# A change to a kernel

A Trainium2 kernel in Tile. Each change is traced through the code before it is run; then its result is given, and at the end why.

## The inputs

The reference program's inputs, by name, type and shape:

~~~text
L0_attn_hidden_states: float32 [2, 512, 512]
L0_attn_Wq: float32 [4096, 512]
L0_attn_Wk: float32 [1024, 512]
L0_attn_Wv: float32 [1024, 512]
L0_attn_Wo: float32 [512, 4096]
L0_attn_Wg: float32 [4096, 512]
L0_attn_Win: float32 [32, 512]
L0_attn_dt_bias: float32 [32]
L0_attn_A_log_bias: float32 [32]
L0_attn_gnorm_w: float32 [128]
L0_ffn_weight: float32 [512, 512]
L0_ffn_wscale: float32 [512, 1]
L0_ffn_wbias: float32 [512, 1]
L0_c: float32 [2, 512]
L0_wmod: float32 [512, 3072]
L1_attn_wq: float32 [512, 512]
L1_attn_bq: float32 [512]
L1_attn_wk: float32 [512, 128]
L1_attn_bk: float32 [128]
L1_attn_wv: float32 [512, 128]
L1_attn_bv: float32 [128]
L1_ffn_W_res: float32 [16, 512]
L1_ffn_W_pre: float32 [4, 512]
L1_ffn_W_post: float32 [4, 512]
L1_ffn_H_res_base: float32 [4, 4]
L1_ffn_H_pre_base: float32 [4]
L1_ffn_H_post_base: float32 [4]
L1_ffn_gate: float32 [1]
L1_ffn_W_branch: float32 [128, 128]
L1_c: float32 [2, 512]
L1_wmod: float32 [512, 3072]
~~~

## The kernel

This version passes the check below. Parts that the changes do not touch are left out, as marked.

~~~python
from contextlib import ExitStack, contextmanager, nullcontext
import numpy as np
import concourse.bass as bass
import concourse.tile as tile
from concourse import mybir
from concourse._compat import with_exitstack
FP = mybir.dt.float32
FR = mybir.dt.float32r
W1 = 2
PT, OUT = 16, 1
S1, S2, MT, OT, OP = 3, 3, 2, 2, 2
QS = 6
HOLD = 33
UPS = 400, 400, 400, 400
RATES = None, None, None, None
HEAD = 16
UP = 400
RAW = 4
POP = 1
TWO, LAG0 = 0, 10
HL, RA, ZL, XC, XP = 0, 0, 100, 100, 1
UPO = 600
LASTUP = 1500
SPLIT0, SPLIT1 = 16, 16
AHEAD = 4
FIRST = 53
PER = 3
LATE, LATE1 = 2, 12
LAG = 10
AF = mybir.ActivationFunctionType
ALU = mybir.AluOpType
AX = mybir.AxisListType
PSUM = bass.MemoryType.PSUM
P = 128
B, L, HID = 2, 512, 512
NC = L // P
KC = HID // P
# ... lines 38 to 40 left out
NS, NITER = 4, 50
INV_TAU = 10.0
LN_EPS = 1e-5
RMS_EPS0 = 1e-5
RMS_EPS1 = 1.1920929e-07
SA, CA, GA, SB, CB, GB = range(6)
@with_exitstack
def tile_adaln(ctx: ExitStack, tc: tile.TileContext, a: dict, out: bass.AP):
    nc = tc.nc
    ck = ctx.enter_context(tc.tile_pool(name="ck", bufs=1))
    raws = ctx.enter_context(tc.tile_pool(name="raw", bufs=RAW))
    wts = ctx.enter_context(tc.tile_pool(name="w", bufs=1))
    small = ctx.enter_context(tc.tile_pool(name="small", bufs=4))
    wk = ctx.enter_context(tc.tile_pool(name="wk", bufs=2))
    dram = ctx.enter_context(tc.tile_pool(name="dram", bufs=1, space=bass.MemoryType.DRAM))
    psp = ctx.enter_context(tc.tile_pool(name="ps", bufs=2, space=PSUM))
    class Aligned:
        def __init__(self, pool):
            self.pool = pool
        def tile(self, shape, dt, **kw):
            whole = int(np.prod(shape[1:])) * 4 % 2048 == 0
            return self.pool.tile(shape, dt, **kw, **({"align_bytes": 2048} if whole else {}))
    ck, raws, wts, wk = Aligned(ck), Aligned(raws), Aligned(wts), Aligned(wk)
    table = nc.scalar.preload_act_table_set("natural_log_exp_and_others")
    def act(o, i, func, **kw):
        ins = nc.scalar.activation(o, i, func, **kw)
        tc.add_manual_dep(
            ins.ins, table.ins.name,
            mybir.DependencyInfo(mybir.DependencyClass.NoSync, mybir.DependencyReason.DATA),
            reason="the activation table",
        )
        return ins.ins
    room0 = ck.tile([P, 2048], FP, name="room0")
    used0 = [0]
    def keep(shape):
        m = int(np.prod(shape[1:]))
        t = room0[0:shape[0], used0[0]:used0[0] + m]
        used0[0] += m
        if len(shape) == 2:
            return t
        names = "abc"[:len(shape) - 1]
        return t.rearrange(
            f"p ({' '.join(names)}) -> p {' '.join(names)}", **{n: k for n, k in zip(names, shape[1:])}
        )
# ... lines 85 to 92 left out
    xres = ck.tile([P, B * NC, HID], FP, name="xres")
    x = [xres[:, tt, :] for tt in range(B * NC)]
    def rsqrt(dst, src, eps, scale=1.0):
        shp = [P, dst.shape[1]]
        v = small.tile(shp, FP, name="rs_v")
        nc.vector.tensor_scalar(v, src, scale, eps, ALU.mult, ALU.add)
        act(dst, v, AF.Ln)
        act(dst, dst, AF.Exp, scale=-0.5)
        t = small.tile(shp, FP, name="rs_t")
        nc.vector.scalar_tensor_tensor(t, dst, -0.5, dst, ALU.mult, ALU.mult)
        nc.vector.tensor_tensor(t, t, v, ALU.mult)
        nc.vector.scalar_tensor_tensor(dst, t, 1.5, dst, ALU.add, ALU.mult)
    half_ = keep([P, 2])
    nc.gpsimd.memset(half_, -0.5)
    def rsqrt_pool(dst, src, eps, scale=1.0):
        shp = [P, dst.shape[1]]
        v = small.tile(shp, FP, name="rs_v")
        nc.gpsimd.tensor_scalar(v, src, scale, eps, ALU.mult, ALU.add)
        nc.gpsimd.tensor_tensor(dst, v, half_[:, 0:shp[1]], ALU.pow)
# ... lines 112 to 115 left out
    def extra(k):
        traced = nc.cur_bb.bb.instructions
        n = len(traced)
        yield
        beside.setdefault(k, []).extend(traced[n:])
    past = set()
    def gated(k):
        for e, m in anchor.items():
            if e != "free" and m.name not in past:
                past.add(m.name)
                for i in beside.get(k, ()):
                    if m.engine == i.engine:
                        tc.add_manual_dep(m, i.name, order_only, reason="the work beside keeps its place")
    @contextmanager
    def behind():
        traced = nc.cur_bb.bb.instructions
        n = len(traced)
        yield
        for i in list(traced[n:]):
            for a_ in anchor.values():
                if a_.engine == i.engine:
                    tc.add_manual_dep(i, a_.name, order_only, reason="not before its phase")
    def temp(shape, dt, name, bufs=2):
        return wk.tile(shape, dt, name=name, bufs=bufs)
    def bank(shape, name, bufs=2):
        return psp.tile(shape, FP, name=name, bufs=bufs)
    def normalised(dst, src, root):
        mv = small.tile([P, 2], FP, name="mv")
        st = small.tile([P, 6], FP, name="bnst")
        nc.vector.bn_stats(st, src)
        nc.vector.bn_aggr(mv, st)
        rstd = small.tile([P, 1], FP, name="rstd")
        root(rstd, mv[:, 1:2], LN_EPS)
        nc.vector.tensor_scalar(dst, src, mv[:, 0:1], rstd, ALU.subtract, ALU.mult)
    hT = [[ck.tile([P, KC, L], FR, name=f"h{k}{b}", tag=f"h{k}{b}") for k in "hl"] for b in range(B)]
    def norm(src, root=rsqrt_pool):
        xn = temp([P, HID], FP, "xn")
        normalised(xn, src, root)
        return xn
    def modulated(b, c, xn, modT, k, also=None):
        cs = slice(c * P, (c + 1) * P)
        ps = bank([P, KC, P], "ps_tr")
        for kc in range(KC):
            nc.tensor.transpose(ps[:, kc, :], xn[:, kc * P:(kc + 1) * P], ident)
        ht = temp([P, KC, P], FP, "ht")
        for kc in range(KC):
            nc.scalar.activation(
                ht[:, kc, :], ps[:, kc, :], AF.Identity, bias=modT[:, k, kc, b:b + 1],
                scale=modT[:, k + 1, kc, b:b + 1],
            )
        hh, hl = hT[b]
        if also and not k:
            nc.vector.tensor_copy(hh[:, :, cs], ht)
        else:
            nc.scalar.copy(hh[:, :, cs], ht)
        nc.vector.tensor_tensor(hl[:, :, cs], ht, hh[:, :, cs].bitcast(FP), ALU.subtract)
        if also:
            also(cs, ht)
    def raw_tile(load):
        raw = raws.tile([P, KC * P], FP, name="raw")
        nc.sync.dma_start(out=raw, in_=load)
        return raw
    def split(tag, load, bufs=1, after=None):
        return halves(tag, raw_tile(load), bufs, after)
    def halves(tag, raw, bufs=1, after=None):
        hi = wts.tile([P, KC * P], FR, name=f"{tag}_h", bufs=bufs)
        lo = wts.tile([P, KC * P], FR, name=f"{tag}_l", bufs=bufs)
        cast = nc.scalar.copy(hi, raw).ins
        if after is not None:
            tc.add_manual_dep(cast, after.name, order_only, reason="not needed before")
        nc.gpsimd.tensor_tensor(lo, raw, hi.bitcast(FP), ALU.subtract)
        return hi, lo
    W = {}
    def load_stationary(n, g, hh):
        W[n, hh] = split(f"{n}{hh}", a[n][g, hh].rearrange("p k n -> p (k n)"))
    def load_gate(g):
        for kc in range(KC):
            W["wg", kc] = split(f"wg{kc}", a["wg0"][kc, g])
    def load_out(g, after=None):
        for hh in range(REP0):
            W["wo", hh] = split(f"wo{hh}", a["wo0"][g, hh], after=after)
    def passes(ps, terms):
        n = 3 * len(terms)
        i = 0
        for (lh, ll), (rh, rl) in terms:
            for l, r in ((lh, rh), (lh, rl), (ll, rh)):
                nc.tensor.matmul(ps, lhsT=l, rhs=r, start=i == 0, stop=i == n - 1)
                i += 1
    def silu_rows(n):
        t = keep([P, KC, 32])
        c = keep([P, KC, B])
        e = keep([P, KC, B])
        nc.vector.memset(t, 0.0)
        nc.sync.dma_start(out=c, in_=a[f"c{n}T"].rearrange("(k p) b -> p k b", p=P))
        nc.vector.tensor_scalar(e, c, -80.0, None, ALU.max)
        act(e, e, AF.Exp, scale=-1.0)
        nc.vector.tensor_scalar(e, e, 1.0, None, ALU.add)
        nc.vector.reciprocal(e, e)
        nc.vector.tensor_tensor(t[:, :, 0:B], c, e, ALU.mult)
        return t
    def columns(dst, rows, kinds):
        n = rows.shape[0]
        tp = bank([P, KC, n], "mtp")
        for kc in range(KC):
            nc.tensor.transpose(tp[:, kc, :], rows[:, kc * P:(kc + 1) * P], ident[0:n, 0:n])
        for i, (r, k) in enumerate(kinds):
            nc.vector.tensor_scalar(
                dst[:, k], tp[:, :, 32 * r:32 * r + B], 1.0 if k % 2 else 0.0, None, ALU.add
            )
    mrow = dram.tile([2, 6, B, HID], FP, name="mrow")
    modT = [keep([P, 4, KC, B]) for n in range(2)]
    def mod_load(n, kinds, kc):
        return [raw_tile(a[f"wmod{n}"][kc * P:(kc + 1) * P, r * HID:(r + 1) * HID]) for r in kinds]
    def mod_mm(ps, n, kc, ws, start, stop):
        for i, w in enumerate(ws):
            nc.tensor.matmul(ps[32 * i:32 * i + 32, :], lhsT=sc[n][:, kc, :], rhs=w, start=start, stop=stop)
    def mod_rest(n, rows):
        if n == 0:
            columns(modT[n], rows, ((0, 2), (1, 3)))
        else:
            columns(modT[n], rows[0:64], ((0, 2), (1, 3)))
            nc.vector.tensor_scalar(rows[32:64, :], rows[32:64, :], 1.0, None, ALU.add)
            for i, r in enumerate((SB, CB)):
                nc.sync.dma_start(out=mrow[n, r], in_=rows[32 * i:32 * i + B, :])
        gates = slice(64, P)
        sgn = temp([P, HID], FP, "msgn")
        nc.vector.tensor_scalar(sgn[gates], rows[gates], 0.0, 2.0, ALU.is_ge, ALU.mult)
        nc.vector.tensor_scalar(sgn[gates], sgn[gates], -1.0, None, ALU.add)
        ab = temp([P, HID], FP, "mab")
        nc.vector.scalar_tensor_tensor(ab[gates], rows[gates], -1.0, rows[gates], ALU.mult, ALU.max)
        nc.vector.scalar_tensor_tensor(ab[gates], ab[gates], 0.25, sgn[gates], ALU.max, ALU.mult)
        for i, r in ((2, GA), (3, GB)):
            nc.sync.dma_start(out=mrow[n, r], in_=ab[32 * i:32 * i + B, :])
    mod_jobs = [
        (n, kinds, kc)
        for n, kinds in ((0, (SB, CB, GA, GB)), (1, (SA, CA)), (1, (SB, CB, GA, GB)))
        for kc in range(KC)
    ]
    mod_now = {}
    def mod_piece(load):
        if mod_now.get("w"):
            n, kinds, kc = mod_now["job"]
            m = 32 * len(kinds)
            ps = bank([m, HID], "mps")
            mod_mm(ps, n, kc, mod_now.pop("w"), True, True)
            if kc == 0:
                mod_now["rows"] = ck.tile([P, HID], FP, name="mrows")
                nc.vector.tensor_copy(mod_now["rows"][0:m], ps)
            else:
                rows = mod_now["rows"]
                nc.vector.tensor_tensor(rows[0:m], rows[0:m], ps, ALU.add)
                if kc == KC - 1:
                    if len(kinds) == 2:
                        columns(modT[n], rows[0:m], ((0, 0), (1, 1)))
                    else:
                        mod_rest(n, rows)
        if load and mod_jobs:
            mod_now["job"] = job = mod_jobs.pop(0)
            mod_now["w"] = mod_load(*job)
    sh4 = [P, REP0, P]
    xin = []
    def load_x(b):
        for c in range(NC):
            t = wts.tile([P, HID], FP, name="xin", bufs=8)
            nc.sync.dma_start(out=t, in_=a["x"][(b * NC + c) * P:(b * NC + c + 1) * P, :])
            xin.append(t)
    load_x(0)
    sc = [silu_rows(0)]
    first = []
    for kc in range(KC):
        for i, r in enumerate((SA, CA)):
            w = wts.tile([P, HID], FP, name="wm", bufs=8)
            nc.sync.dma_start(out=w, in_=a["wmod0"][kc * P:(kc + 1) * P, r * HID:(r + 1) * HID])
            first.append(w)
    ident = keep([P, P])
    nc.sync.dma_start(out=ident, in_=a["c_ident"])
    win = keep([P, KC, H0])
    nc.sync.dma_start(out=win, in_=a["WinT"].rearrange("(k p) h -> p k h", p=P))
    dtb, alog = keep([P, 1]), keep([P, 1])
    for c in range(NC):
        nc.sync.dma_start(out=dtb[c * H0:(c + 1) * H0], in_=a["dt_bias"])
        nc.sync.dma_start(out=alog[c * H0:(c + 1) * H0], in_=a["A_log"])
    act(alog, alog, AF.Exp)
    gn = keep([P, 1])
    nc.sync.dma_start(out=gn, in_=a["gnorm"])
    rope = ck.tile([P, 2, L], FP, name="rope0")
    ps = bank([64, HID], "mps")
    for kc in range(KC):
        mod_mm(ps, 0, kc, first[2 * kc:2 * kc + 2], kc == 0, kc == KC - 1)
    rows = temp([64, HID], FP, "rows")
    nc.vector.tensor_copy(rows, ps)
    columns(modT[0], rows, ((0, 0), (1, 1)))
    gcol = keep([P, 3, NC, B * H0])
    ngc, dtc, wdc = gcol[:, 0], gcol[:, 1], gcol[:, 2]
    cdb = keep([P, NC, B * H0])
    g_dram = [dram.tile([NC * H0, P], FP, name=f"g_dram{b}") for b in range(B)]
    upto, all1 = temp([P, P], FP, "upto", 1), temp([P, P], FP, "all1", 1)
    nc.gpsimd.memset(all1, 1.0)
    nc.gpsimd.affine_select(
        out=upto, in_=all1, pattern=[[1, P]], compare_op=ALU.is_ge, fill=0.0, base=0, channel_multiplier=-1,
    )
    def decays(b):
        zps = psp.tile([P, P], FP, name="zps")
        def also(cs, ht):
            for kc in range(KC):
                nc.tensor.matmul(zps[cs.start // NC:cs.stop // NC], lhsT=win[:, kc, :], rhs=ht[:, kc, :], start=kc == 0, stop=kc == KC - 1)
        if b == 0:
            for c in range(NC):
                modulated(b, c, norm(xin[c], rsqrt), modT[0], 0, also=also)
        else:
            mv = small.tile([P, NC, 2], FP, name="mv4")
            rstd = small.tile([P, NC], FP, name="rstd4")
            for c in range(NC):
                st = small.tile([P, 6], FP, name="bnst")
                nc.vector.bn_stats(st, xin[NC + c])
                nc.vector.bn_aggr(mv[:, c, :], st)
            rsqrt(rstd, mv[:, :, 1], LN_EPS)
            for c in range(NC):
                xn = temp([P, HID], FP, "xn")
                nc.vector.tensor_scalar(xn, xin[NC + c], mv[:, c, 0:1], rstd[:, c:c + 1], ALU.subtract, ALU.mult)
                modulated(b, c, xn, modT[0], 0, also=also)
        row = lambda n: temp([P, P], FP, f"d_{n}")
        z, e, u, rest, dt = row("z"), row("e"), row("u"), row("rest"), row("dt")
        nc.vector.tensor_scalar(z, zps, dtb, None, ALU.add)
        nc.vector.scalar_tensor_tensor(e, z, -1.0, z, ALU.mult, ALU.min)
        act(e, e, AF.Exp)
        nc.vector.tensor_scalar(u, e, 1.0, None, ALU.add)
        nc.vector.scalar_tensor_tensor(rest, u, -1.0, e, ALU.add, ALU.subtract)
        act(dt, u, AF.Ln)
        act(u, dt, AF.Exp, scale=-1.0)
        nc.vector.tensor_tensor(rest, rest, u, ALU.mult)
        nc.vector.tensor_tensor(dt, dt, rest, ALU.subtract)
        nc.vector.scalar_tensor_tensor(dt, z, 0.0, dt, ALU.max, ALU.add)
        nc.vector.tensor_scalar(e, dt, alog, -1.0, ALU.mult, ALU.mult)
        tp = psp.tile([P, NC, H0], FP, name="gtp")
        tp2 = tp.rearrange("p c h -> p (c h)")
        nc.tensor.transpose(tp2, e, ident)
        gT = row("gT")
        nc.scalar.copy(gT, tp2)
        tp = psp.tile([P, NC, H0], FP, name="gtp")
        tp2 = tp.rearrange("p c h -> p (c h)")
        nc.tensor.matmul(tp2, lhsT=gT, rhs=upto, start=True, stop=True)
        G = row("G")
        nc.scalar.copy(G, tp2)
        nc.sync.dma_start(out=g_dram[b], in_=G)
        glast = G[:, P - 1:P]
        cd = small.tile([P, 1], FP, name="cd")
        act(cd, glast, AF.Exp)
        dg = row("cdg")
        nc.scalar.activation(dg, ident, AF.Copy, scale=cd)
        tp = psp.tile([P, NC, H0], FP, name="gtp")
        nc.tensor.matmul(tp.rearrange("p c h -> p (c h)"), lhsT=all1, rhs=dg, start=True, stop=True)
        nc.scalar.copy(cdb[:, :, b * H0:(b + 1) * H0], tp)
        nc.vector.tensor_scalar(e, G, glast, None, ALU.subtract)
        act(e, e, AF.Exp, scale=-1.0)
        anchor["decays"] = nc.vector.tensor_tensor(e, e, dt, ALU.mult).ins
        for k, src in enumerate((G, dt, e)):
            tp = psp.tile([P, NC, H0], FP, name="gtp")
            nc.tensor.transpose(tp.rearrange("p c h -> p (c h)"), src, ident)
            nc.scalar.activation(gcol[:, k, :, b * H0:(b + 1) * H0], tp, AF.Copy, scale=1.0 if k else -1.0)
    def hcol(b, kc):
        return hT[b][0][:, kc, :], hT[b][1][:, kc, :]
    def project(n, hh, b):
        hi, lo = W[n, hh]
        ps = bank([P, L], "pps")
        passes(ps, [((hi[:, kc * P:(kc + 1) * P], lo[:, kc * P:(kc + 1) * P]), hcol(b, kc)) for kc in range(KC)])
        return ps
    def apply_rope(dst, ps, late=False):
        rot = wk.tile([P, L], FP, name="rot", bufs=2)
        nc.vector.tensor_tensor(rot[0:64, :], ps[64:P, :], rope[64:P, 1, :], ALU.mult)
        nc.vector.tensor_tensor(rot[64:P, :], ps[0:64, :], rope[0:64, 1, :], ALU.mult)
        xc_ = wk.tile([P, L], FP, name="xcos", bufs=1)
        if late:
            nc.scalar.copy(xc_, ps)
            nc.gpsimd.tensor_tensor(xc_, xc_, rope[:, 0, :], ALU.mult)
        else:
            nc.vector.tensor_tensor(xc_, ps, rope[:, 0, :], ALU.mult)
        sp = lambda t: t.rearrange("p (c i) -> p c i", c=NC)
        nc.gpsimd.tensor_tensor(dst, sp(xc_), sp(rot), ALU.add)
    def exact(src, name, shape):
        hi = wk.tile(shape, FR, name=f"{name}h", bufs=2)
        lo = wk.tile(shape, FR, name=f"{name}l", bufs=2)
        nc.scalar.copy(hi, src)
        nc.vector.tensor_tensor(lo, src, hi.bitcast(FP), ALU.subtract)
        return hi, lo
    def token_major(src, name):
        t = wk.tile([P, NC, P], FP, name=name, bufs=2)
        tp = psp.tile([P, NC, P], FP, name="ttp")
        for c in range(NC):
            nc.tensor.transpose(tp[:, c, :], src[:, c, :], ident)
        nc.scalar.copy(t, tp)
        return t
    def keys_token_major(src):
        tp = psp.tile([P, NC, P], FP, name="ttp")
        for c in range(NC):
            nc.tensor.transpose(tp[:, c, :], src[:, c, :], ident)
        return exact(tp, "kt", [P, NC, P])
    def gate(b, c):
        ps = bank([P, REP0 * P], "gps")
        cs = slice(c * P, (c + 1) * P)
        passes(ps, [((hT[b][0][:, kc, cs], hT[b][1][:, kc, cs]), W["wg", kc]) for kc in range(KC)])
        s = wk.tile([P, REP0 * P], FP, name="sg", bufs=3)
        act(s, ps, AF.Exp, scale=-1.0)
        nc.vector.tensor_scalar(s, s, 3e38, None, ALU.min)
        act(s, s, AF.Ln, bias=1.0)
        act(s, s, AF.Exp, scale=-1.0)
        nc.vector.tensor_tensor(s, ps, s, ALU.mult)
        return s
    def scores(u):
        g, b, c = u["at"]
        r0 = b * H0 + g * REP0
        q, kT = u["q"], u["kT"]
        gb = wk.tile(sh4, FP, name="gb", bufs=2)
        h0 = g * REP0
        anchor["sp"] = nc.sync.dma_start(out=gb, in_=g_dram[b][c * H0 + h0:c * H0 + h0 + REP0].partition_broadcast(P)).ins
        dec = wk.tile(sh4, FP, name="dec", bufs=2)
        anchor["pool"] = nc.gpsimd.affine_select(
            out=dec, in_=gb, pattern=[[0, REP0], [1, P]], compare_op=ALU.is_ge, fill=-1e30,
            base=0, channel_multiplier=-1,
        ).ins
        for h in range(REP0):
            anchor["act"] = act(dec[:, h, :], dec[:, h, :], AF.Exp, bias=ngc[:, c, r0 + h:r0 + h + 1])
        sps = psp.tile(sh4, FP, name="sps", bufs=2)
        if "kh" in u:
            kh, kl = u["kh"]
            passes(sps, [((kh[:, c, :], kl[:, c, :]), exact(q[:, c], "q", sh4))])
        else:
            anchor["pe"] = nc.tensor.matmul(sps, lhsT=kT[:, c, :], rhs=q[:, c], start=True, stop=True).ins
        for h in range(REP0):
            anchor["dve"] = nc.vector.scalar_tensor_tensor(
                dec[:, h, :], sps[:, h, :], dtc[:, c, r0 + h:r0 + h + 1], dec[:, h, :], ALU.mult, ALU.mult
            ).ins
        u["pr"] = dec
        if c:
            u["qg"] = gb
            act(gb, gb, AF.Exp)
            nc.gpsimd.tensor_tensor(gb, gb, q[:, c], ALU.mult)
    def state(u, st):
        g, b, c = u["at"]
        r0 = b * H0 + g * REP0
        xw = wk.tile(sh4, FP, name="xw", bufs=2)
        nc.gpsimd.tensor_tensor(
            xw, u["v"][:, c, :].unsqueeze(1).to_broadcast(sh4),
            wdc[:, c, r0:r0 + REP0].unsqueeze(2).to_broadcast(sh4), ALU.mult,
        )
        cps = psp.tile(sh4, FP, name="cps", bufs=2)
        if type(u["kt"]) is tuple:
            kh, kl = u["kt"]
            passes(cps, [((kh[:, c, :], kl[:, c, :]), exact(xw, "xw", sh4))])
        else:
            nc.tensor.matmul(cps, lhsT=u["kt"][:, c, :], rhs=xw, start=True, stop=True)
        ns = wk.tile(sh4, FP, name="st", bufs=2)
        if c == 0:
            nc.scalar.copy(ns, cps)
        else:
            for h in range(REP0):
                nc.vector.scalar_tensor_tensor(
                    ns[:, h, :], st[:, h, :], cdb[:, c, r0 + h:r0 + h + 1], cps[:, h, :], ALU.mult, ALU.add
                )
        return ns
    def mix(u):
        g, b, c = u["at"]
        st, sg = u.get("st"), u["sg"]
        yps = psp.tile(sh4, FP, name="yps", bufs=2)
        for h in range(REP0):
            nc.tensor.matmul(yps[:, h, :], lhsT=u["pr"][:, h, :], rhs=u["v"][:, c, :], start=True, stop=not c)
            if c:
                nc.tensor.matmul(yps[:, h, :], lhsT=u["qg"][:, h, :], rhs=st[:, h, :], start=False, stop=True)
        ss = wk.tile([P, REP0], FP, name="ss")
        u["z"] = z = wk.tile(sh4, FP, name="z", bufs=2)
        for h in range(REP0):
            nc.scalar.activation(z[:, h, :], yps[:, h, :], AF.Square, accum_out=ss[:, h:h + 1])
        act(ss, ss, AF.Ln, bias=eps_r0, scale=1.0 / D0)
        act(ss, ss, AF.Exp, scale=-0.5)
        for h in range(REP0):
            nc.vector.scalar_tensor_tensor(
                z[:, h, :], yps[:, h, :], ss[:, h:h + 1], sg[:, h * P:(h + 1) * P], ALU.mult, ALU.mult
            )
    def turn(u):
        ztp = psp.tile(sh4, FP, name="ztp", bufs=2)
        for h in range(REP0):
            nc.tensor.transpose(ztp[:, h, :], u["z"][:, h, :], ident)
        u["zh"] = zh = wk.tile(sh4, FR, name="zh", bufs=2)
        u["zl"] = zl = wk.tile(sh4, FR, name="zl", bufs=2)
        if units.index(u) < ZL:
            nc.scalar.activation(zh, ztp, AF.Copy, scale=gn)
            nc.vector.scalar_tensor_tensor(zl, ztp, gn, zh.bitcast(FP), ALU.mult, ALU.subtract)
        else:
            nc.scalar.activation(u["z"], ztp, AF.Copy, scale=gn)
            nc.scalar.copy(zh, u["z"])
            nc.gpsimd.tensor_tensor(zl, u["z"], zh.bitcast(FP), ALU.subtract)
    def project_out(u):
        g, b, c = u["at"]
        zh, zl = u["zh"], u["zl"]
        ops = bank([P, HID], "ops")
        passes(ops, [((zh[:, h, :], zl[:, h, :]), W["wo", h]) for h in range(REP0)])
        t = b * NC + c
        if g == 0:
            nc.scalar.copy(x[t], ops)
        else:
            nc.vector.tensor_tensor(x[t], x[t], ops, ALU.add)
        if g == KV0 - 1:
            xin = raws.tile([P, HID], FP, name="raw")
            nc.sync.dma_start(out=xin, in_=a["x"][t * P:(t + 1) * P, :])
            ga = raws.tile([P, HID], FP, name="raw")
            nc.sync.dma_start(out=ga, in_=mrow[0, GA, b].partition_broadcast(P))
            nc.gpsimd.tensor_tensor(x[t], x[t], ga, ALU.mult)
            nc.gpsimd.tensor_tensor(x[t], x[t], xin, ALU.add)
    qbuf = [ck.tile([P, NC, REP0, P], FP, name=f"q{n}") for n in range(2)]
    def load_ffn(kc):
        w = raw_tile(a["ffwT"][kc * P:(kc + 1) * P, :])
        neg = temp([P, HID], FP, "neg", 1)
        nc.vector.tensor_scalar(neg, w, 0.0, None, ALU.is_lt)
        W["ffw", kc] = wts.tile([P, HID], FR, name=f"ffw{kc}", bufs=1)
        nc.vector.scalar_tensor_tensor(W["ffw", kc], w, 0.0, neg, ALU.is_gt, ALU.subtract)
    def load_ffn_rows(b):
        gb = raw_tile(mrow[0, GB, b].partition_broadcast(P))
        for n in ("wscale", "wbias"):
            W[n] = wts.tile([P, HID], FP, name=n, bufs=1)
            nc.sync.dma_start(out=W[n], in_=a[n].partition_broadcast(P))
            nc.gpsimd.tensor_tensor(W[n], W[n], gb, ALU.mult)
    def sum_h(cs, ht):
        h4 = temp([P, L], FP, "hsum", 1)
        nc.gpsimd.tensor_tensor(h4[:, 0:2 * P], ht[:, 0:2].rearrange("p k i -> p (k i)"), ht[:, 2:4].rearrange("p k i -> p (k i)"), ALU.add)
        nc.gpsimd.tensor_tensor(h4[:, 2 * P:3 * P], h4[:, 0:P], h4[:, P:2 * P], ALU.add)
        ps = bank([P, KC, P], "ps_tr")
        nc.tensor.matmul(ps[:, 0, 0:2], lhsT=h4[:, 2 * P:3 * P], rhs=ones2, start=True, stop=True)
        l1c["sum"] = small.tile([P, 1], FP, name="hsum1")
        nc.scalar.copy(l1c["sum"], ps[:, 0, 0:1])
# ... lines 545 to 558 left out
    q_dram = [dram.tile([H1, 32, L], FP, name=f"q_dram{b}") for b in range(B)]
    k_dram = [dram.tile([KV1, 32, L], FP, name=f"k_dram{b}") for b in range(B)]
    l1c = {}
    def load_l1(b):
        W["wk1", 0] = split("w1", a["wk1"].rearrange("p k n -> p (k n)"), W1)
        W["wv1", 0] = split("w1", a["wv1"].rearrange("p k n -> p (k n)"), W1)
    def load_rope1():
        l1c["rope"] = [temp([P, L], FP, f"rope1{k}", 1) for k in range(2)]
        for k in range(2):
            nc.sync.dma_start(out=l1c["rope"][k], in_=a["c_rope1"][:, k * L:(k + 1) * L])
        if "bias" not in l1c:
            l1c["bias"] = keep([P, 6])
            nc.sync.dma_start(out=l1c["bias"], in_=a["bias1"])
    def load_l1q(t):
        W["wq1", t] = split("w1", a["wq1"][t].rearrange("p k n -> p (k n)"), W1)
    def biased(n, t, i, b):
        raw = temp([P, L], FP, "raw1")
        nc.scalar.activation(raw, project(n, t, b), AF.Identity, bias=l1c["bias"][:, i:i + 1])
        return raw
# ... lines 578 to 590 left out
    v_dram = [dram.tile([P, L], FP, name=f"v_dram{b}") for b in range(B)]
    def project_kv(b):
        rope_halves("wk1", 0, 4, b, k_dram[b])
        nc.sync.dma_start(out=v_dram[b], in_=biased("wv1", 0, 5, b))
    def project_q(b, t):
        rope_halves("wq1", t, t, b, q_dram[b][8 * t:8 * t + 8])
    ends = [(KV0 - AHEAD) * B * NC + AHEAD * NC - NC + 1, KV0 * B * NC - NC + 1]
    def tail(n):
        if n % 8 in (3, 4, 5, 6) and n < 40:
            mod_piece(load=n % 8 < 6)
        for b in range(B):
# ... lines 602 to 617 left out
            if 1 <= c < NC + 1:
                modulated(b, c - 1, l1c["a", c - 1], modT[0], 2, also=sum_h)
                l1c["sums", c - 1] = l1c["sum"]
            if 2 <= c < NC + 2:
# ... lines 622 to 624 left out
            if 4 <= c < NC + 4:
                modulated(b, c - 4, l1c["b", c - 4], modT[1], 0)
            if c == 8:
                l1c["there", b] = True
                project_kv(b)
                project_q(b, 0)
# ... lines 631 to 633 left out
    Q = L // 2
    NQ = Q // P
    KS, KM = 96, 100
    ksd = {}
    holder = {}
    def layer1_keys(js=(0, 1)):
        for j in js:
            for s in range(2):
                ksd[j, s] = temp([P, L], FR, f"ks{j}{s}", 1)
                nc.gpsimd.memset(ksd[j, s].bitcast(FP)[0:KM], 0.0)
                nc.gpsimd.memset(ksd[j, s].bitcast(FP)[KS:KS + 2 + 2 * s], 1.0)
                if s:
                    nc.gpsimd.memset(ksd[j, s].bitcast(FP)[KS:KS + 2], 0.0)
# ... lines 647 to 649 left out
    def keys_of(s):
        d = {"q": qbuf[s % 2]}
        d["kT"] = wk.tile([P, NC, P], FP, name="kT", bufs=2)
        apply_rope(d["kT"], project("wk0", 0, steps[s][1]), s >= XC)
        if s < SPLIT0:
            d["kh"] = exact(d["kT"], "k", [P, NC, P])
        for u in units[s * NC:(s + 1) * NC]:
            u.update(d)
    def values_of(s):
        b = steps[s][1]
        kT = units[s * NC]["kT"]
        kt = keys_token_major(kT) if s < SPLIT1 else token_major(kT, "kt")
        vT = wk.tile([P, NC, P], FP, name="vT", bufs=1)
        nc.scalar.copy(vT.rearrange("p c i -> p (c i)"), project("wv0", 0, b))
        for u in units[s * NC:(s + 1) * NC]:
            u["kt"] = kt
        return vT
    def values_turned(s, vT):
        v = token_major(vT, "v")
        for u in units[s * NC:(s + 1) * NC]:
            u["v"] = v
    def query_of(s, hh):
        apply_rope(units[s * NC]["q"][:, :, hh, :], project("wq0", hh, steps[s][1]), s >= XC)
    def key_tile(i):
        return i % 2 if i < TWO else (i - TWO + 2) % 3
    def key_rows(i):
        j = key_tile(i)
        if j == 2 and (2, 0) not in ksd:
            layer1_keys((2,))
        return [ksd[j, s] for s in range(2)]
    def keys1(i):
        b, t = order[i]["b"], order[i]["t"]
        order[i]["ks"] = key_rows(i)
        holder[key_tile(i)] = i
        for s in range(2):
            for r, m in ((0, 32), (32, 16)):
                nc.sync.dma_start(
                    out=order[i]["ks"][s].bitcast(FP)[48 * s + r:48 * s + r + m], in_=k_dram[b][2 * t + s, 0:m]
                )
# ... lines 689 to 704 left out
    def values1(b):
        vT = temp([P, L], FP, "vT1")
        nc.sync.dma_start(out=vT, in_=v_dram[b])
        vps = psp.tile([P, NC, P], FP, name="vps1")
        for c in range(NC):
            nc.tensor.transpose(vps[:, c, :], vT[:, c * P:(c + 1) * P], ident)
        va[b] = [temp([P, 2, KV1, 32], FP, f"va{k}") for k in range(2)]
        for k in range(2):
# ... lines 713 to 718 left out
    def urgent(st):
        return tc.high_priority(LASTUP) if st is order[-1] else nullcontext()
    def maxima(st, k):
        with urgent(st):
            maxima_(st, k)
    def weigh(st, k):
        with urgent(st):
            weigh_(st, k)
    def finish(j):
        with urgent(quads[j]["st"]):
            finish_(j)
    def maxima_(st, k):
# ... lines 731 to 733 left out
        if j == 0:
            st["m"] = small.tile([P, NQ * 2, 2], FP, name="m")
        for qt in range(NQ):
            ps = psp.tile([P, L], FP, name="s1", bufs=S1)
            anchor["pe"] = nc.tensor.matmul(
                ps, lhsT=st["qs"][rp][0:KS, i, qt * P:(qt + 1) * P], rhs=st["ks"][s][0:KS],
                start=True, stop=True,
            ).ins
            anchor["dve"] = nc.vector.tensor_reduce(
                st["m"][:, 2 * qt + s, i:i + 1], ps, AX.X, ALU.max, negate=True
            ).ins
        if j == 3:
            m2 = small.tile([P, NQ * 2, 2, 2], FR, name="m2")
# ... lines 747 to 753 left out
            mt = psp.tile([8, Q], FP, name="mt", bufs=MT)
            for qt in range(NQ):
                nc.tensor.transpose(
                    mt[:, qt * P:(qt + 1) * P],
                    m2[:, 2 * qt:2 * qt + 2].bitcast(FP).rearrange("p a b c -> p (a b c)"), ident,
                )
            mm = temp([8, L], FR, "mm")[:, 0:Q]
            nc.scalar.copy(mm, mt)
            anchor["sp"] = nc.sync.dma_start(out=st["qs"][rp].bitcast(FP)[96:100], in_=mm.bitcast(FP)).ins
    def weigh_(st, k):
# ... lines 764 to 769 left out
        for i in range(2):
            ps = psp.tile([P, 2, Q], FP, name="s2", bufs=S2)
            for j in range(2):
                kt = 2 * kp + j
                nc.tensor.matmul(
                    ps[:, j, :], lhsT=st["ks"][s][0:KM, kt * P:(kt + 1) * P], rhs=st["qs"][rp][0:KM, i, :],
                    start=True, stop=True,
                )
            p = wts.tile([P, 2, Q], FP, name="pt", bufs=PT)
# ... lines 779 to 781 left out
    def outputs(j):
        qd = quads[j]
        st = qd["st"]
        op = psp.tile([P, 2, Q], FP, name="op", bufs=OP)[:, 0, :]
        first = None
        with tc.high_priority(LASTUP if st is order[-1] else UPO):
            for kt in range(NC):
                for r in (3, 0, 1, 2):
# ... lines 790 to 793 left out
                    if first is None:
                        first = mm
                        last_pt = qd["last"]
                        for m in (anchor["pe"], last_pt):
                            tc.add_manual_dep(mm, m.name, order_only, reason="behind the scores at hand")
                    else:
                        tc.add_manual_dep(mm, first.name, order_only, reason="one run of column tiles")
# ... lines 801 to 804 left out
    def finish_(j):
# ... lines 806 to 808 left out
        ot = psp.tile([P, NQ, REP0, 32], FP, name="ot", bufs=OT)
        for qt in range(NQ):
            nc.tensor.transpose(
                ot[:, qt].rearrange("p a b -> p (a b)"), qd["os"][:, qt * P:(qt + 1) * P], ident
            )
        rc = small.tile([P, NQ, REP0], FP, name="rc")
# ... lines 815 to 825 left out
    def load_gates1():
        nc.gpsimd.memset(gates1, 1.0)
        for b in range(B):
            ga = mrow[1, GA, b].rearrange("(t s w i d) -> s i d t w", t=4, s=2, w=2, i=2)
            for r in range(REP0):
                for w in range(2):
                    nc.sync.dma_start(
                        out=gates1[32 * r:32 * r + D1, b].rearrange("d (t w) -> d t w", w=2)[:, :, w],
                        in_=ga[r // 2, r % 2][:, :, w],
                    )
    def row_tiles(b, kinds):
        for r in kinds:
            t = wts.tile([P, HID], FP, name=f"row{r}", bufs=1 if r == GA else 2)
            nc.sync.dma_start(out=t, in_=mrow[1, r, b].partition_broadcast(P))
            rows1[b, r] = t
    l2c = {}
    cc24 = [keep([P, 48]) for b in range(B)]
    def weights24(b):
        if b == 0:
            l2c["room"] = ck.tile([P, 512], FP, name="room1")
# ... lines 846 to 848 left out
        for kc in range(KC):
            for i, k in enumerate((3, 2)):
                nc.gpsimd.tensor_scalar(
                    wb[:, kc, 24 * i:24 * i + 24], w24[:, kc, :], modT[1][:, k, kc, b:b + 1], None, ALU.mult
                )
        cps = psp.tile([P, 48], FP, name="lps")
# ... lines 855 to 860 left out
    def opening(S, last):
# ... lines 862 to 866 left out
        h = [ck.tile([P, HID], FP, name=f"h{b}{c0 + c}") for c in range(n)]
        ht = [t[:, k] for t in [wk.tile([P, 2, n * P], FP, name=f"ht1{k}", bufs=1) for k in range(2)] for k in range(2)]
        for kc in range(KC):
            ps = psp.tile([P, n * P], FP, name="hps")
            for c in range(n):
                nc.tensor.transpose(ps[:, c * P:(c + 1) * P], xs[c][:, kc * P:(kc + 1) * P], ident)
            nc.scalar.copy(ht[kc], ps)
        lps = psp.tile([P, n, 24], FP, name="lps")
# ... lines 875 to 880 left out
        lg = small.tile([P, n, 24], FP, name="lg")
        ss = small.tile([P, n], FP, name="ss_")
        sq = wts.tile([P, HID], FP, name="sq", bufs=2)
        mv = small.tile([P, n, 2], FP, name="mv4")
        rstd = small.tile([P, n], FP, name="rstd4")
        for c in range(n):
            st = small.tile([P, KC, 6], FP, name="bnst4")
# ... lines 888 to 904 left out
        rs = small.tile([P, n], FP, name="rs_")
# ... lines 906 to 911 left out
    def branch(S):
        n, h, lg = S["n"], S["h"], S["lg"]
        sm = small.tile([P, n, 2, NS], FP, name="sm")
        m8 = small.tile([P, n, 2], FP, name="m8")
# ... lines 916 to 918 left out
        tc.add_manual_dep(m, S["first"].name, order_only, reason="behind the chain's first iteration")
# ... lines 920 to 926 left out
        for c in range(n):
            xt = psp.tile([P, P], FP, name="xpt")
            for k in range(NS):
                dg = wts.tile([P, P], FP, name="dgx", bufs=2)
# ... lines 931 to 934 left out
            yp = psp.tile([P, P], FP, name="ybp")
            nc.tensor.matmul(yp, lhsT=xpT, rhs=wbr, start=True, stop=True)
            nc.scalar.copy(yb[:, c, :], yp)
            yield
# ... lines 939 to 942 left out
    def chain_room(n, last):
        room = temp([P, 512], FP, "sinkhorn", 4)
        used = [0]
        def carve(shape):
            m = int(np.prod(shape[1:]))
            t = room[:, used[0]:used[0] + m]
            used[0] += m
            if len(shape) == 4:
                return t.rearrange("p (c i j) -> p c i j", i=NS, j=shape[3])
            return t.rearrange("p (c i) -> p c i", i=NS)
        R = {k: carve([P, n, NS, NS]) for k in ("z", "t", "y", "K")}
# ... lines 954 to 957 left out
    def part(R, lo, hi):
        return {k: t[:, lo:hi] for k, t in R.items()}
# ... lines 960 to 984 left out
        def sums(dst, y):
            if last:
                nc.vector.tensor_reduce(dst, y, AX.X, ALU.add)
            else:
                h2 = R["pairs"]
                nc.gpsimd.tensor_tensor(h2, y[:, :, :, 0:2], y[:, :, :, 2:4], ALU.add)
                nc.gpsimd.tensor_tensor(dst, h2[:, :, :, 0], h2[:, :, :, 1], ALU.add)
# ... lines 992 to 1012 left out
    def result(S, R):
        hr, n = R["y"], S["n"]
        nc.vector.tensor_tensor(hr, R["K"], over(R["fa"]), ALU.mult)
        nc.vector.tensor_tensor(hr, hr, along(R["fb"]), ALU.mult)
        hrf = hr.rearrange("p c i j -> p c (i j)")
        for c in range(n):
            nc.vector.scalar_tensor_tensor(hrf[:, c, :], hrf[:, c, :], gt[:, 0:1], diag, ALU.mult, ALU.add)
        S["hr"] = hr
    def put(S, c, f, src, other):
        t = S["b"] * NC + S["c0"] + c
        nc.vector.tensor_tensor(f, src, rows1[S["b"], GB], ALU.mult)
        other.tensor_tensor(f, f, S["xs"][c], ALU.add)
        nc.sync.dma_start(out=out[t * P:(t + 1) * P, :], in_=f)
    def diagonal(dg, w):
        nc.scalar.activation(dg, ident, AF.Copy, scale=w)
    def branch_on_tensor(S, c):
        S["ps", c] = mps = psp.tile([P, NS, P], FP, name=f"mix{S['c0'] + c}", bufs=1)
        dg = wts.tile([P, NS + 1, P], FP, name="dg", bufs=2)
        for i in range(NS):
            diagonal(dg[:, i], S["sm"][:, c, 1, i:i + 1])
            nc.tensor.matmul(mps[:, i], lhsT=dg[:, i], rhs=S["yb"][:, c], start=i == 0, stop=False)
    def mixed_on_tensor(S, c, other):
# ... lines 1035 to 1040 left out
        for i in range(NS):
            dg = wts.tile([P, NS + 1, P], FP, name="dg", bufs=2)
# ... lines 1043 to 1049 left out
        f = wts.tile([P, NS * P], FP, name="fout", bufs=2)
        put(S, c, f, mps.rearrange("p i c -> p (i c)"), other)
        yield
    def branch_on_scalar(S, c):
        S["f", c] = f = wts.tile([P, NS, P], FP, name="foutb", bufs=1)
        for i in range(NS):
            nc.scalar.activation(f[:, i], S["yb"][:, c, :], AF.Copy, scale=S["sm"][:, c, 1, i:i + 1])
    def mixed_on_vector(S, c):
        f = S["f", c]
        hv = S["h"][c].rearrange("p (i c) -> p i c", i=NS)
        for i in range(NS):
            for j in range(NS):
                nc.vector.scalar_tensor_tensor(
                    f[:, i], hv[:, j], S["hr"][:, c, i, j:j + 1], f[:, i], ALU.mult, ALU.add
                )
            yield
        ff = f.rearrange("p i c -> p (i c)")
        put(S, c, ff, ff, nc.gpsimd)
        yield
    RENEW = 25,
    def streams0(c0):
        S = {"b": 0, "c0": c0, "n": 2}
        yield from opening(S, False)
        R = chain_room(2, False)
        yield from first_iteration(S, R)
        yield from S["branch"]
        yield from iterations(R, range(1, NITER), RENEW, False)
        result(S, R)
        for c in range(2):
            yield from mixed_on_tensor(S, c, nc.gpsimd)
    joint = {}
    def streams1a():
        S = joint["a"] = {"b": 1, "c0": 0, "n": 2}
        yield from opening(S, True)
        R = joint["R"] = chain_room(4, True)
        yield from first_iteration(S, part(R, 0, 2))
        yield from S["branch"]
        yield from iterations(part(R, 0, 2), range(1, HEAD + 1), (HEAD,), True)
    def streams1b(ahead):
        S = {"b": 1, "c0": 2, "n": 2}
        yield from opening(S, True)
        yield from ahead
        A, R = joint["a"], joint["R"]
        yield from first_iteration(S, part(R, 2, 4))
        def branches():
            yield from S["branch"]
            branch_on_tensor(S, 1)
            yield
            branch_on_scalar(S, 0)
            yield
            for c in range(2):
                branch_on_tensor(A, c)
                yield
        side.append((1, branches(), UP))
        yield from iterations(R, range(1, NITER - HEAD), RENEW, True)
        result(A, part(R, 0, 2))
        side.append((None, mixed_on_tensor(A, 0, nc.gpsimd), UP))
        side.append((None, mixed_on_tensor(A, 1, nc.gpsimd), UP))
        yield from iterations(part(R, 2, 4), range(NITER - HEAD, NITER), RENEW, True)
        result(S, part(R, 2, 4))
        last = [mixed_on_tensor(S, 1, nc.vector), mixed_on_vector(S, 0)]
# ... lines 1111 to 1119 left out
    def aside(n):
        for e in list(side):
            for _ in range(n if e[0] is None else min(n, e[0])):
                with tc.high_priority(e[2]):
                    over = next(e[1], "end") == "end"
                if over:
                    side.remove(e)
                    break
    def load_step(i):
        if i < len(order):
            o = order[i]
            o["i"] = i
            o["qs"] = queries1(i)
    n_pieces = 8 * len(order)
    at = [0]
    def begin():
        with behind():
            load_gates1()
        load_step(0)
        keys1(0)
        values1(0)
    def slack(p):
        return LAG0 if p < HOLD else min(LAG, LAG0 + p - HOLD)
# ... lines 1143 to 1271 left out
def _constants():
    f = np.float32
    def angles(d):
        inv = (f(1.0) / f(10000.0) ** (np.arange(0, d, 2, dtype=f) / f(d))).astype(f)
        ang = (np.arange(L, dtype=f)[None, :] * inv[:, None]).astype(f).astype(np.float64)
        return np.cos(ang).astype(f), np.sin(ang).astype(f)
# ... lines 1278 to 1282 left out
    rope1 = np.concatenate([np.tile(cos, (16, 1)), np.tile(np.concatenate([-sin, sin], 0), (8, 1))], 1)
# ... lines 1284 to 1287 left out
def _stationary(w, n):
    return w.reshape(KV0, n, P, KC, P).transpose(0, 1, 4, 3, 2)
def _columns(w):
    return w.reshape(KC, P, -1, P).transpose(2, 1, 0, 3)
def kernel(**inputs):
# ... lines 1293 to 1327 left out
    aps = {
        k[3:]: nc.dram_tensor(k, v.shape, mybir.dt.from_np(v.dtype), kind="ExternalInput").ap()
        for k, v in arrays.items()
    }
    out = nc.dram_tensor("out", (B * L, HID), FP, kind="ExternalOutput").ap()
    with tile.TileContext(nc, auto_bufs=True, schedule_with_timeline_sim=True) as tc:
        tile_adaln(tc, aps, out)
    r = run_bass_kernel_spmd(nc, [arrays], core_ids=[0])
    return r.results[0]["out"].reshape(B, L, HID)
~~~

## The check

Each version is built for the chip and then run in the instruction-level simulator with its race detector on. The run must end, and the outputs must be finite and agree with the reference within bounds. A version can fail by a data race, a semaphore race, a deadlock, NaN or inf, wrong values, a read of memory that it has not written, or a refusal by the build. The simulator fills memory that was never written with NaN and refuses most reads of bytes that still belong to an earlier tile. Tile gives a tile its slot at its first write; tiles of one tag take their slots in the order in which the code first writes them, while other ready work may be reordered; a deadlock over slots is found when the kernel is built.

## Change 1, to the kernel above

~~~diff
--- before.py
+++ after.py
@@ -320,6 +320,10 @@
             for kc in range(KC):
                 nc.tensor.matmul(zps[cs.start // NC:cs.stop // NC], lhsT=win[:, kc, :], rhs=ht[:, kc, :], start=kc == 0, stop=kc == KC - 1)
         if b == 0:
+            for i in range(7):
+                nc.tensor.matmul(
+                    zps[0:4 * KC * B], lhsT=modT[0].rearrange("p k c b -> p (k c b)"), rhs=ident, start=True, stop=True
+                )
             for c in range(NC):
                 modulated(b, c, norm(xin[c], rsqrt), modT[0], 0, also=also)
         else:
~~~

### Trace

1. The single hunk sits in `decays(b)`, at the head of the `if b == 0:` branch.
   - It adds seven matmuls, each with `start=True, stop=True`.
   - Each writes `zps[0:4 * KC * B]`, the PSUM tile made at the top of `decays`.
   - The stationary operand is `modT[0]` viewed as `p (k c b)`. The moving operand is `ident`.
   - No new tag, pool or name appears.

2. Shapes. `KC = 512 // 128 = 4` and `B = 2`, so `4 * KC * B = 32`. `modT[0]` is `keep([P, 4, KC, B])`, 32 fp32 per partition, which is contiguous, so the merged view is [128, 32]. `ident` is [128, 128] fp32. The product is [32, 128], and the output slice is 32 partitions by 128 columns of fp32, or 512 bytes per partition in one bank. Both operands are fp32 in SBUF and the output is in PSUM starting at partition 0. The operands are legal.

3. Does the leftover of these matmuls spoil the real sums in `zps`? For chunk c = 0, `cs` is 0..128, so `also` writes `zps[0:32]` with `start=kc == 0`. The Trainium skill's PSUM page states that a `first_mm` matmul clears the bits over its bank and quadrants and overwrites. At kc = 0 the 32x128 area is replaced, and kc = 1, 2, 3 add to it. For c = 1 the area is `zps[32:64]`, and for c = 3 `zps[96:128]`, which are other quadrants that the added matmuls never touch. The values left in rows 0..31 are therefore gone before `nc.vector.tensor_scalar(z, zps, dtb, ...)` reads them.

4. Do the seven writes collide with one another or with other engines? All are TensorE writes to the same quadrant and bank, full-height in K, and matmuls start and complete in program order on that engine. The VectorE reader of `zps` comes after all of them in the code, and Tile orders it behind the writers. No bank conflict arises here.

5. Who writes `ident` before the read? `nc.sync.dma_start(out=ident, in_=a["c_ident"])` is printed ahead of `decays`, and the matmul waits on it as a tracked dependency. Closed.

6. Who writes `modT[0]` before the read? The view covers k = 0, 1, 2, 3.
   - `columns(modT[0], rows, ((0, 0), (1, 1)))` runs before `decays` is defined and writes `dst[:, 0]` and `dst[:, 1]`, that is elements 0..7 and 8..15 of each partition.
   - k = 2 and k = 3, elements 16..31, are written by `columns(modT[n], rows, ((0, 2), (1, 3)))` inside `mod_rest` for n = 0.

7. When does `mod_rest(0, ...)` run? Only `mod_piece` calls it, at `kc == KC - 1` of the first four `mod_jobs`, `(0, (SB, CB, GA, GB), kc)`. The printed caller is `tail(n)`, under `n % 8 in (3, 4, 5, 6)`. The first trip n = 3 only loads kc 0; n = 4, 5, 6 consume kc 0, 1, 2; the fourth piece is loaded at n = 5 and consumed at n = 6 or a later trip, so a correction is needed on that count.

8. Corrected count: n = 3 loads kc 0; n = 4 uses it and loads kc 1; n = 5 uses kc 1 and loads kc 2; n = 6 has `load` False and uses kc 2. n = 11 loads kc 3 and n = 12 uses it, calling `mod_rest`. That is well into the unit sequence, whose `scores` already need `ngc`, `dtc` and `g_dram`, all products of `decays(0)`. The sequencing lines of the main loop are left out, but this data flow places `decays(0)` first.

9. Does anything else fill elements 16..31? `keep` only carves `room0`, and no printed line memsets `room0`; `silu_rows` clears its own carve with `nc.vector.memset(t, 0.0)`, which suggests that the room starts unfilled. Lines 85 to 92 and 112 to 115 are unseen and no fill is assumed from them. So the first added matmul reads 16 columns per partition that nothing has written, which hold the NaN fill.

10. Does the overwrite in step 3 save it? It keeps NaN out of `z`, but the read itself has already taken place. Tile can only order the later `columns` write behind this read, so no schedule supplies the data first.

11. Weighing: shapes, PSUM accumulation and ordering close. The read of `modT[0][:, 2:4]` before its only writer is certain on every schedule. The forecast is a refused read of unwritten memory at the first added matmul.

Verdict before the run: it reads memory that it has not written, or goes out of bounds (chance of passing: 8 in 100).

### Result

The version read memory that it had not written, or went out of bounds.

~~~text
RuntimeError: Attempt to read data for sbuf tensor room0_76 (id: 6) accessed memory that's partially uninitialized
~~~

## Trying a fix

Steps 6 and 9 found this fault: the message's `room0_76` is `room0`, from which `keep` carves `modT[0]`, partly uninitialized at k = 2 and 3. The repair must read only k = 0 and 1; clearing the rest would add writes that the matmuls do not need.

~~~diff
--- before.py
+++ after.py
@@ -323,5 +323,5 @@
             for i in range(7):
                 nc.tensor.matmul(
-                    zps[0:4 * KC * B], lhsT=modT[0].rearrange("p k c b -> p (k c b)"), rhs=ident, start=True, stop=True
+                    zps[0:2 * KC * B], lhsT=modT[0][:, 0:2].rearrange("p k c b -> p (k c b)"), rhs=ident, start=True, stop=True
                 )
             for c in range(NC):
~~~

Both `columns` writes of k = 0 and 1 come before `decays(0)`, and the slice is 16 contiguous columns, so each of the seven matmuls reads written data and fills `zps[0:16]`. The matmul at kc = 0 with `start` then replaces rows 0 to 31. The remaining risk is that `zps` takes its PSUM slot earlier and shifts the schedule; no new tag or tile is added, so this weighs little. Chance of passing: 90 in 100.

The patched version passed the check.

The pass confirms that the read of k = 2 and 3 was the fault and that the seven narrower matmuls fit; the patched version was not run on a chip. The patch cures the fault, since the unwritten columns are no longer read. It gives up half of the stationary columns, so rows 16 to 31 of the added product. The words "must read only k = 0 and 1" were too strong: a memset of `modT[0][:, 2:4]` before the matmuls would also give the read a writer and would keep the full width. That was not run.

## Why change 1 failed

The deciding rule is the check's own: every element that an operand of a plain matmul names must be written before it is read, whatever becomes of the result. Before the change no printed line read `modT[0]` as a whole: the printed calls of `modulated` in `decays` pass k = 0 and so use only k and k + 1, both written by then.

On a chip the outputs would very likely be unharmed: stale columns reach only rows 16..31 of `zps`, and `also` then overwrites `zps[0:32]` with `start=kc == 0`, which by the Trainium skill's PSUM page clears the bits and overwrites. Not run.

The trace in hindsight. Steps 6 and 9 decided it and hold. Step 7 is false in "the fourth piece is loaded at n = 5 and consumed at n = 6 or a later trip": kc 3 is loaded at n = 11 and consumed at n = 12, as step 8 corrects. Step 9 rested partly on the left-out lines 85 to 92 and 112 to 115, and step 8 on the unprinted main loop; the message settles that part of the bytes read was still unwritten, and the pass of the patched version bears out that the missing part was k = 2 and 3.

To carry over. When an added instruction reads a whole carved tile that is filled in parts, list the writer of each index range and check that every one is traced before the read; a later overwrite of the result does not excuse the read.
